# A change to a kernel

A Trainium2 kernel in Tile for eight cores. Each change is traced through the code before it is run; then its result is given, and at the end why.

## The inputs

From the reference program:

~~~python
kernel_name = 'mk_cond_seq_d1_seqx_r2_b22e02'
~~~

The reference program's inputs, by name, type and shape, before any split over the cores:

~~~text
x: bfloat16 [2, 2048, 576]
cond_1152: bfloat16 [2, 576]
L0_cond_W_qkv: bfloat16 [576, 1728]
L0_cond_b_qkv: bfloat16 [1728]
L0_cond_W_proj: bfloat16 [576, 576]
L0_cond_b_proj: bfloat16 [576]
L0_cond_W_fc1: bfloat16 [576, 2304]
L0_cond_b_fc1: bfloat16 [2304]
L0_cond_W_fc2: bfloat16 [2304, 576]
L0_cond_b_fc2: bfloat16 [576]
L0_cond_W_ada: bfloat16 [576, 3456]
L0_cond_b_ada: bfloat16 [3456]
~~~

## The kernel

This version passes the check below.

~~~python
import concourse.bass as bass
import concourse.tile as tile
from concourse import mybir
from concourse.masks import make_identity
from contextlib import ExitStack
BF = mybir.dt.bfloat16
F32 = mybir.dt.float32
ACT = mybir.ActivationFunctionType
ALU = mybir.AluOpType
B, L, C, H, D, FF = 2, 2048, 576, 16, 36, 2304
GROUPS = [list(range(8))]
KT = [(k * 128, min(128, C - k * 128)) for k in range(5)]
NS = 0.513
R = 64
EPS = 1e-6
def input_shard_spec():
    return {
        "x": (("core_a",), None, None),
        "cond_1152": (("core_a",), None),
    }
def kernel(tc, ins, outs):
    with ExitStack() as es:
        es.enter_context(tc.manual_schedule(engines={mybir.EngineType.PE, mybir.EngineType.Pool}))
        _body(tc, es, ins, outs)
class Misc:
    SWITCH = 218.0
    def __init__(self):
        self.tasks = []
        self.done = set()
        self.now = 0.0
        self.open = None
    def add(self, gen, tag=None, chain=None, cost=0.0, front=False):
        t = {"g": gen, "tag": tag, "chain": chain, "ready": 0.0, "cost": cost}
        if front:
            self.tasks.insert(front - 1, t)
        else:
            self.tasks.append(t)
    def left(self):
        return sum(max(0.0, t["cost"]) for t in self.tasks)
    def _pick(self, force):
        if self.open is not None:
            return self.open
        seen = set()
        best = None
        for t in self.tasks:
            if t["chain"] not in seen or t["chain"] is None:
                if t["ready"] <= self.now:
                    return t
                if best is None or t["ready"] < best["ready"]:
                    best = t
            seen.add(t["chain"])
        if force and best is not None:
            self.now = max(self.now, best["ready"])
            return best
        return None
    def step(self, force=False):
        t = self._pick(force)
        if t is None:
            return None
        try:
            v = next(t["g"])
        except StopIteration:
            self.tasks.remove(t)
            if t["tag"]:
                self.done.add(t["tag"])
            self.open = None
            return 0.0
        if isinstance(v, tuple):
            t["ready"] = self.now + v[1]
            self.open = None
            return 0.0
        self.open = t
        t["cost"] -= v
        self.now += v
        return v
    def run(self, budget):
        spent = 0.0
        while spent < budget:
            v = self.step()
            if v is None:
                break
            spent += v
        if spent:
            self.now += self.SWITCH
        return spent
    def need(self, tag):
        while tag not in self.done:
            assert self.step(force=True) is not None
    def seg(self, tag, n=1):
        t = next((t for t in self.tasks if t["tag"] == tag), None)
        while t is not None and n:
            v = next(t["g"], None)
            if v is None:
                self.tasks.remove(t)
                self.done.add(tag)
                return
            if isinstance(v, tuple):
                n -= 1
    def drain(self):
        while self.tasks:
            self.step(force=True)
def _body(tc, es, ins, outs):
    nc = tc.nc
    ec = es.enter_context
    x, cond, out = ins["x"], ins["cond_1152"], outs[0]
    w_qkv, b_qkv = ins["L0_cond_W_qkv"], ins["L0_cond_b_qkv"]
    w_proj, b_proj = ins["L0_cond_W_proj"], ins["L0_cond_b_proj"]
    w_fc1, b_fc1 = ins["L0_cond_W_fc1"], ins["L0_cond_b_fc1"]
    w_fc2, b_fc2 = ins["L0_cond_W_fc2"], ins["L0_cond_b_fc2"]
    w_ada, b_ada = ins["L0_cond_W_ada"], ins["L0_cond_b_ada"]
    cp = ec(tc.sbuf_pool(name="const", bufs=1))
    wk = ec(tc.sbuf_pool(name="work", bufs=2))
    ovA = ec(tc.sbuf_pool(name="ovA", bufs=1))
    ovB = ec(tc.sbuf_pool(name="ovB", bufs=1))
    ovX = ec(tc.sbuf_pool(name="ovX", bufs=1))
    psS = ec(tc.psum_pool(name="psS", bufs=2))
    psA = ec(tc.psum_pool(name="psA", bufs=1))
    psM = ec(tc.psum_pool(name="psM", bufs=2))
    def kn_aug(k):
        return 128 if k < 4 else 65
    def load_ktiled(dst, w, b, c0, c1, eng):
        eng.dma_start(out=dst[:, 0:4, :], in_=w[0:512, c0:c1].rearrange("(k p) c -> p k c", p=128))
        eng.dma_start(out=dst[0:64, 4, :], in_=w[512:576, c0:c1])
        eng.dma_start(out=dst[64:65, 4, :], in_=b[c0:c1].rearrange("(o c) -> o c", o=1))
    ET = mybir.EngineType
    start = ExitStack()
    start.enter_context(tc.manual_schedule(engines={ET.PE, ET.Pool, ET.DVE, ET.Activation, ET.SP}))
    ident = cp.tile([128, 128], BF, name="ident")
    make_identity(nc, ident[:])
    crow = cp.tile([1, C], BF, name="crow")
    nc.sync.dma_start(out=crow[:], in_=cond[:, :])
    wadaA = ovA.tile([128, 5, 2, C], BF, name="wadaA", offset=0)
    wadaB = ovB.tile([128, 5, 4, C], BF, name="wadaB", offset=0)
    def ada_w(kn, k, sec, c0, c1):
        return wadaA[0:kn, k, sec, c0:c1] if sec < 2 else wadaB[0:kn, k, sec - 2, c0:c1]
    xT = [cp.tile([128, 5, 512], BF, name=f"xT{rc}") for rc in range(4)]
    xr = [ovX.tile([128, 4, C], BF, name=f"xr{rc}", offset=4608 * rc) for rc in range(4)]
    def load_xr(rc, eng):
        eng.dma_start(out=xr[rc][:], in_=x[0, rc * 512:(rc + 1) * 512, :].rearrange("(t p) c -> p t c", p=128))
    def load_xT(rc, eng):
        rows = slice(rc * 512, (rc + 1) * 512)
        eng.dma_start_transpose(xT[rc][:, 0:4, :], x[0, rows, 0:512])
        eng.dma_start_transpose(xT[rc][:, 4:5, :], x[0, rows, 448:576])
    nc.sync.dma_start(out=xr[0][:, 0:2, :], in_=x[0, 0:256, :].rearrange("(t p) c -> p t c", p=128))
    wA = wadaA[:].rearrange("p k s c -> p k (s c)")
    nc.scalar.dma_start(out=wA[64:65, 4, :], in_=b_ada[0:1152].rearrange("(o c) -> o c", o=1))
    nc.scalar.dma_start(out=wA[0:64, 4, :], in_=w_ada[512:576, 0:1152])
    nc.scalar.dma_start(out=wA[:, 0:4, :], in_=w_ada[0:512, 0:1152].rearrange("(k p) c -> p k c", p=128))
    pid_s = nc.sync.partition_id()
    hg_s = nc.sync.snap(pid_s % 4)
    wraw = ovA.tile([128, 5, 3, 144], BF, name="wraw", offset=11520)
    braw = cp.tile([1, 3, 144], BF, name="braw")
    for s in range(3):
        c0 = hg_s * 144 + s * C
        nc.sync.dma_start(out=wraw[:, 0:4, s, :], in_=w_qkv[0:512, bass.ds(c0, 144)].rearrange("(k p) c -> p k c", p=128))
    nc.sync.dma_start(out=wraw[64:128, 4, :, :], in_=w_qkv[512:576, :].rearrange("p (s c) -> p s c", s=3)[:, :, bass.ds(hg_s * 144, 144)])
    nc.sync.dma_start(out=braw[:], in_=b_qkv[:].rearrange("(o s c) -> o s c", o=1, s=3)[:, :, bass.ds(hg_s * 144, 144)])
    pid_p = nc.gpsimd.partition_id()
    hg_p = nc.gpsimd.snap(pid_p % 4)
    zero = cp.tile([128, 512], BF, name="zero")
    nc.gpsimd.memset(zero[:], 0.0)
    onec = cp.tile([128, 1], BF, name="onec")
    nc.vector.memset(onec[:], 1.0)
    ones = cp.tile([1, 128], BF, name="ones")
    nc.vector.memset(ones[:], 1.0)
    twos = cp.tile([1, 64], BF, name="twos")
    nc.vector.memset(twos[:], 2.0)
    nhalf = cp.tile([128, 4], F32, name="nhalf")
    nc.vector.memset(nhalf[:], -0.5)
    wq = cp.tile([128, 5, 432], BF, name="wq")
    nc.vector.memset(wq[0:64, 4, :], 0.0)
    lcs = cp.tile([128, 4], BF, name="lcs")
    nc.vector.memset(lcs[:], -1.0)
    nc.vector.memset(lcs[:, 3:4], 0.0)
    lsh = cp.tile([128, 5, 4], BF, name="lsh")
    nc.vector.memset(lsh[:], 0.0)
    e3 = cp.tile([1, 4], BF, name="e3")
    nc.vector.memset(e3[:], 0.0)
    nc.vector.memset(e3[:, 3:4], 1.0)
    stg = [cp.tile([128, 8, 64], BF, name=f"stg{i}") for i in range(4)]
    for t in stg:
        nc.vector.memset(t[:, :, 36:64], 0.0)
        nc.vector.memset(t[:, 4:8, 36:37], 1.0)
    def pm():
        return psM.tile([128, 512], F32, name="pm", tag="pm")
    pc = pm()
    for k, (k0, kn) in enumerate(KT):
        nc.tensor.matmul(pc[0:kn, k:k + 1], crow[0:1, k0:k0 + kn], ones[0:1, 0:1], start=(k == 0), stop=True, skip_group_check=True)
    ccol = cp.tile([128, 5], F32, name="ccol")
    nc.vector.memset(ccol[:], 0.0)
    nc.vector.tensor_copy(ccol[:, 0:4], pc[:, 0:4])
    nc.vector.tensor_copy(ccol[0:64, 4:5], pc[0:64, 4:5])
    sg = cp.tile([128, 5], F32, name="sg")
    nc.scalar.activation(sg[:], ccol[:], ACT.Tanh, scale=0.5)
    for h in range(2):
        if h:
            nc.sync.dma_start(out=xr[0][:, 2:4, :], in_=x[0, 256:512, :].rearrange("(t p) c -> p t c", p=128))
        hs = slice(256 * h, 256 * h + 256)
        nc.sync.dma_start_transpose(xT[0][:, 0:4, hs], x[0, hs, 0:512])
        nc.sync.dma_start_transpose(xT[0][:, 4:5, hs], x[0, hs, 448:576])
    for rc in range(1, 4):
        load_xr(rc, nc.sync)
        load_xT(rc, nc.sync)
    nc.vector.tensor_scalar(sg[:], sg[:], 0.5, 0.5, ALU.mult, ALU.add)
    scol = cp.tile([128, 5], BF, name="scol")
    nc.vector.tensor_mul(scol[:], sg[:], ccol[:])
    nc.vector.memset(scol[64:65, 4:5], 1.0)
    nm2 = cp.tile([4, 1], F32, name="nm2")
    nc.vector.tensor_scalar(nm2[:], ident[0:4, 2:3], -1.0, None, ALU.mult)
    sbc = cp.tile([128, 5, 128], BF, name="sbc")
    v = cp.tile([128, 16, 4, 64], BF, name="v")
    nc.vector.memset(v[:, :, :, 36:64], 0.0)
    nc.vector.memset(v[:, :, :, 36:37], 1.0)
    def ada_cols(sec, tiles):
        pa = pm()
        for i, (j, o0, j0, jn) in enumerate(tiles):
            for k in range(5):
                nc.tensor.matmul(pa[o0:o0 + jn, j:j + 1], ada_w(kn_aug(k), k, sec, j0, j0 + jn), scol[0:kn_aug(k), k:k + 1],
                                 start=(i == 0 and k == 0), stop=(k == 4), skip_group_check=True)
        return pa
    MSA = [(k, 0, 128 * k, 128) for k in range(4)] + [(4, 64, 512, 64)]
    MLP = [(2 * b + h, 0, 288 * h + 128 * b, 128) for b in range(2) for h in range(2)] + [(4, 32 * h, 288 * h + 256, 32) for h in range(2)]
    aug = {}
    rsr = cp.tile([128, 16], F32, name="rsr")
    stt = {}
    def warm(n, late=False):
        pw = psA.tile([128, 512], F32, name="acc0") if late else psS.tile([128, 2, 512], F32, name="s")[:, 0, :]
        for _ in range(n):
            nc.tensor.matmul(pw[:, :], ident[:], zero[:], start=True, stop=True)
    mvs = {}
    junk = cp.tile([128, C], BF, name="junk")
    def mv_of(rc):
        if rc not in mvs:
            mvs[rc] = wk.tile([128, 4, 2], F32, name="mv1")
        return mvs[rc]
    def stats(rc, i0, i1):
        if rc not in stt:
            stt[rc] = wk.tile([128, 4, 12], F32, name="st1")
        for i in range(i0, i1):
            nc.vector.bn_stats(stt[rc][:, i, 0:6], xr[rc][:, i, 0:288])
            nc.vector.bn_stats(stt[rc][:, i, 6:12], xr[rc][:, i, 288:576])
    def aggr(rc, i0, i1):
        mv = mv_of(rc)
        for i in range(i0, i1):
            nc.vector.bn_aggr(mv[:, i, :], stt[rc][:, i, :])
    def stats_act(rc, i):
        mv = mv_of(rc)
        sm = wk.tile([128, 3], F32, name="sm")
        nc.scalar.activation(junk[:], xr[rc][:, i, :], ACT.Copy, accum_out=sm[:, 0:1])
        nc.scalar.activation(sm[:, 1:2], sm[:, 0:1], ACT.Copy, scale=-1.0 / C)
        nc.scalar.activation(mv[:, i, 0:1], sm[:, 0:1], ACT.Copy, scale=1.0 / C)
        nc.scalar.activation(junk[:], xr[rc][:, i, :], ACT.Square, bias=sm[:, 1:2], accum_out=sm[:, 2:3])
        nc.scalar.activation(mv[:, i, 1:2], sm[:, 2:3], ACT.Copy, scale=1.0 / C)
    ves = {}
    def stats_rs(rc, i0, i1):
        n = i1 - i0
        mv = mv_of(rc)
        ve = wk.tile([128, 4], F32, name="ve1")
        ves[rc] = ve
        nc.vector.tensor_scalar_add(ve[:, i0:i1], mv[:, i0:i1, 1], EPS)
        nc.gpsimd.tensor_tensor(rsr[:, 4 * rc + i0:4 * rc + i1], ve[:, i0:i1], nhalf[:, 0:n], ALU.pow)
        if (rc, i0) != (0, 2):
            aug[rc] = wk.tile([128, 4, 4], BF, name="aug")
        a = aug[rc]
        m = mv[:, i0:i1, 0:1]
        nc.vector.tensor_copy(a[:, i0:i1, 0:1], m)
        nc.vector.tensor_copy(a[:, i0:i1, 2:3], m)
        nc.vector.tensor_sub(a[:, i0:i1, 1:2], m, a[:, i0:i1, 0:1])
    def stats_std(rc, i0, i1):
        rs = rsr[:, 4 * rc + i0:4 * rc + i1]
        nc.vector.tensor_mul(aug[rc][:, i0:i1, 3:4], ves[rc][:, i0:i1].rearrange("p (a b) -> p a b", b=1), rs.rearrange("p (a b) -> p a b", b=1))
    def aug_rows(rc, i0, i1, e):
        pt = psM.tile([4, 4, 128], BF, name="pm", tag="pm")
        for i in range(i0, i1):
            nc.tensor.transpose(pt[:, i, :], aug[rc][:, i, :], ident[:])
        d = xT[rc][0:4, 4, 128 * i0:128 * i1], pt[:, i0:i1, :].rearrange("p a b -> p (a b)")
        if e == "a":
            nc.scalar.copy(*d)
        else:
            nc.vector.tensor_copy(*d)
    stats(0, 0, 2)
    aggr(0, 0, 2)
    stats_rs(0, 0, 2)
    stats_std(0, 0, 2)
    sc1 = cp.tile([128, 5], F32, name="sc1")
    warm(12)
    pa = ada_cols(1, MSA)
    nc.vector.tensor_scalar_add(sc1[:, 0:4], pa[:, 0:4], 1.0)
    nc.vector.tensor_scalar_add(sc1[64:128, 4:5], pa[64:128, 4:5], 1.0)
    pa = ada_cols(0, MSA)
    KR = [slice(0, 128)] * 4 + [slice(64, 128)]
    for k in (1, 3):
        nc.scalar.activation(wq[KR[k], k, :], wraw[KR[k], k, :, :].rearrange("p s c -> p (s c)"), ACT.Copy, scale=sc1[KR[k], k:k + 1])
    for k in (0, 2, 4):
        nc.vector.tensor_scalar(wq[KR[k], k, :], wraw[KR[k], k, :, :].rearrange("p s c -> p (s c)"), sc1[KR[k], k:k + 1], None, ALU.mult)
        if k == 0:
            nc.vector.tensor_copy(lsh[:, 0:4, 3], pa[:, 0:4])
            nc.vector.tensor_copy(lsh[64:128, 4, 3:4], pa[64:128, 4:5])
    warm(4)
    aug_rows(0, 0, 2, "a")
    pb = pm()
    nc.tensor.matmul(pb[0:4, 0:432], e3[:], braw[:].rearrange("p s c -> p (s c)"), start=True, stop=False)
    for k in range(5):
        nc.tensor.matmul(pb[0:4, 0:432], lsh[KR[k], k, :], wraw[KR[k], k, :, :].rearrange("p s c -> p (s c)"), start=False, stop=False)
    for i, k in enumerate((0, 1, 2, 3, 4)):
        nc.tensor.matmul(pb[0:4, 0:432], lcs[KR[k], :], wq[KR[k], k, :], start=False, stop=(i == 4))
    hi = cp.tile([4, 432], BF, name="hi")
    nc.vector.tensor_copy(hi[:], pb[0:4, 0:432])
    nc.vector.scalar_tensor_tensor(wq[0:4, 4, :], hi[:], nm2[:, 0:1], pb[0:4, 0:432], ALU.mult, ALU.add)
    load_ktiled(wadaB[:].rearrange("p k s c -> p k (s c)"), w_ada, b_ada, 1152, 3456, nc.sync)
    xown = cp.tile([128, 8, 288], BF, name="xown")
    wproj = cp.tile([128, 5, C], BF, name="wproj")
    load_ktiled(wproj, w_proj, b_proj, 0, C, nc.sync)
    w1 = cp.tile([128, 5, FF], BF, name="w1")
    for hf in range(2):
        nc.sync.dma_start(out=w1[:, hf:4:2, :], in_=w_fc1[288 * hf:288 * hf + 256, :].rearrange("(k p) c -> p k c", p=128))
        nc.sync.dma_start(out=w1[32 * hf:32 * hf + 32, 4, :], in_=w_fc1[288 * hf + 256:288 * hf + 288, :])
    nc.sync.dma_start(out=w1[64:65, 4, :], in_=b_fc1[:].rearrange("(o c) -> o c", o=1))
    w2 = cp.tile([128, 18, C], BF, name="w2")
    nc.sync.dma_start(out=w2[:], in_=w_fc2[:, :].rearrange("(k p) c -> p k c", p=128))
    b2 = cp.tile([1, C], BF, name="b2")
    nc.sync.dma_start(out=b2[:], in_=b_fc2[:].rearrange("(o c) -> o c", o=1))
    pid_v = nc.vector.partition_id()
    b2_v = nc.vector.snap((pid_v // 4) * 2)
    b4_v = nc.vector.snap((pid_v // 4) * 4)
    ot = [cp.tile([R, 640], BF, name=f"ot{i}") for i in range(2)]
    h2s = [cp.tile([128, 5, R], BF, name=f"h2{i}") for i in range(2)]
    flag = cp.tile([1, 1], mybir.dt.int32, name="flag")
    fl = cp.tile([128, 16], BF, name="fl")
    fla = cp.tile([128, 8, 16], BF, name="fla")
    qk = cp.tile([128, 4, L], BF, name="qk")
    def proj_mm(t, dst, c0, c1, k0, k1):
        rc, i = t // 4, t % 4
        for k in range(k0, k1):
            nc.tensor.matmul(dst, xT[rc][:, k, i * 128:(i + 1) * 128], wq[:, k, c0:c1], start=(k == 0), stop=(k == 4), skip_group_check=True)
    def heads(ap):
        return ap.rearrange("p (h d) -> p h d", d=36)
    def put_qk(t, ps, h0, h1):
        nc.vector.tensor_scalar(stg[t % 4][:, h0:h1, 0:36], heads(ps), rsr[:, t:t + 1], None, ALU.mult)
    def put_v(t, ps, e):
        if e == "a":
            nc.scalar.activation(v[:, t, :, 0:36], heads(ps), ACT.Copy, scale=rsr[:, t:t + 1])
        else:
            nc.vector.tensor_scalar(v[:, t, :, 0:36], heads(ps), rsr[:, t:t + 1], None, ALU.mult)
    def cols(ts, m0, m1):
        n = len(ts)
        ps = psM.tile([128, m1 - m0, n, 128], BF, name="pm", tag="pm")
        for i, t in enumerate(ts):
            for m in range(m0, m1):
                nc.tensor.transpose(ps[:, m - m0, i, :], stg[t % 4][:, 2 * m:2 * m + 2, :].rearrange("p a d -> p (a d)"), ident[:])
        nc.vector.tensor_copy(qk[:, m0:m1, ts[0] * 128:(ts[0] + n) * 128], ps[:].rearrange("p m i c -> p m (i c)"))
    def att_s(s, kt):
        st = psS.tile([128, 2, 2, 256], F32, name="s")
        for p in range(2):
            for a in range(2):
                for t in range(2):
                    k0 = kt * 128 + 64 * t
                    nc.tensor.matmul(st[64 * t:64 * t + 64, a, p, :], qk[64 * a:64 * a + 64, 2 + p, k0:k0 + 64], qk[64 * a:64 * a + 64, p, s * 256:(s + 1) * 256],
                                     start=(p == 0), stop=True, skip_group_check=True)
        pr = wk.tile([128, 2, 2, 256], BF, name="pr", bufs=5)
        nc.scalar.activation(pr[:], st[:], ACT.Exp, scale=1.0 / 6.0)
        return pr
    def att_v(pr, kt, acc):
        for p in range(2):
            for a in range(2):
                for t in range(2):
                    nc.tensor.matmul(acc[t][64 * a:64 * a + 64, p, :], v[64 * t:64 * t + 64, kt, 2 * p + a, :], pr[64 * t:64 * t + 64, a, p, :],
                                     start=(kt == 0 and p == 0), stop=(kt == 15), skip_group_check=True)
    def att_sum(acc):
        o = wk.tile([128, 2, 256], F32, name="o", bufs=1)
        nc.vector.tensor_copy(o[:], acc[0][:])
        ob = wk.tile([128, 2, 256], BF, name="ob")
        nc.vector.tensor_add(ob[:], o[:], acc[1][:])
        return ob
    send = [ovX.tile([R, 8, 144], BF, name=f"send{i}", offset=2304 * i) for i in range(2)]
    recv = [ovX.tile([R, 8, 144], BF, name=f"recv{i}", offset=4608 + 2304 * i) for i in range(2)]
    rall = cp.tile([128, 8, 8], F32, name="rall")
    def att_end(s, ob):
        sd = send[s % 2]
        if isinstance(ob, list):
            pt = psM.tile([128, 2, 2, 128], F32, name="pm", tag="pm")
            for i, o in enumerate(ob):
                for p in range(2):
                    for j in range(2):
                        nc.tensor.matmul(pt[:, j, p, :], o[:, p, 128 * j:128 * j + 128], ident[:], start=(i == p == j == 0), stop=(i == 1), skip_group_check=True)
        else:
            pt = psM.tile([128, 2, 2, 128], BF, name="pm", tag="pm")
            for p in range(2):
                for j in range(2):
                    nc.tensor.transpose(pt[:, j, p, :], ob[:, p, 128 * j:128 * j + 128], ident[:])
        pv = pt[:].rearrange("q j p (a d) -> q (j p a) d", d=64)
        r = rall[:, s, :].rearrange("q (h o) -> q h o", o=1)
        nc.vector.reciprocal(r, pv[:, :, 36:37])
        for hh in range(2):
            hs = slice(64 * hh, 64 * hh + 64)
            so = sd[:].rearrange("q (j o) c -> q j o c", o=2)[:, bass.ds(b2_v, 2), hh, :].rearrange("q j (h d) -> q j h d", d=36)
            nc.vector.tensor_tensor(so, pv[hs, :, 0:36].rearrange("q (j h) d -> q j h d", j=2),
                                    r[hs].rearrange("q (j h) o -> q j h o", j=2).to_broadcast([R, 2, 4, 36]), ALU.mult)
    def exchange(s):
        sd, rv = send[s % 2], recv[s % 2]
        with tc.collective(replica_groups=GROUPS, shared_outs=[rv[:]], sems=1) as cc:
            (sem,) = cc.sems
            inc = cc.remote_dma_broadcast_einops(rv[:], sd[:], remote_sem=sem, rearrange="R p S c -> S p R c")
            cc.wait_inc(sem, inc, acquire=[rv[:]])
    g1 = cp.tile([128, C], BF, name="g1")
    g2 = cp.tile([128, 288], F32, name="g2")
    sh2 = cp.tile([128, 5], F32, name="sh2")
    sc2 = cp.tile([128, 5], F32, name="sc2")
    def late_weights():
        nc.vector.tensor_copy(sbc[:], scol[:].rearrange("p (k o) -> p k o", o=1).to_broadcast([128, 5, 128]))
        for hf in range(2):
            cs = slice(hf * 288, (hf + 1) * 288)
            pg = pm()
            for k in range(5):
                kn = kn_aug(k)
                nc.tensor.matmul(pg[:, 0:288], sbc[0:kn, k, :], ada_w(kn, k, 2, cs.start, cs.stop), start=(k == 0), stop=(k == 4))
            nc.vector.tensor_copy(g1[:, cs], pg[:, 0:288])
            yield 5 * 288 * NS
        for sec, dst, one in ((4, sc2, 1.0), (3, sh2, 0.0)):
            pa = ada_cols(sec, MLP)
            nc.vector.tensor_scalar_add(dst[:, 0:4], pa[:, 0:4], one)
            nc.vector.tensor_scalar_add(dst[0:64, 4:5], pa[0:64, 4:5], one)
            yield 1400
        pg = pm()
        for k in range(5):
            kn = kn_aug(k)
            for hf in range(2):
                nc.tensor.matmul(pg[64 * hf:64 * hf + 64, 0:288], sbc[0:kn, k, 0:64], ada_w(kn, k, 5, 288 * hf, 288 * hf + 288),
                                 start=(k == 0), stop=(k == 4), skip_group_check=True)
        nc.vector.tensor_copy(g2[:], pg[:, 0:288])
        yield 5 * 288 * NS
        for k in range(5):
            kn = kn_aug(k)
            nc.vector.tensor_mul(wproj[0:kn, k, :], wproj[0:kn, k, :], g1[0:kn, :])
            yield 1.0
    state = {"tail": False}
    MLP_COST = 7400.0
    def mlp(c, tail):
        q0 = 256 * c
        yield ("gap", 2200.0 if tail else 6500.0)
        o_ = ot[c % 2]
        nc.vector.tensor_copy(o_[:, 0:576].rearrange("p (r c) -> p r c", c=144), recv[c % 2][:, bass.ds(b4_v, 4), :])
        pt = psM.tile([128, 5, R], BF, name="pm", tag="pm")
        for k in range(5):
            nc.tensor.transpose(pt[:, k, :], o_[:, k * 128:(k + 1) * 128], ident[0:R, 0:R])
        oT = wk.tile([128, 5, R], BF, name="oT")
        nc.vector.tensor_copy(oT[:], pt[:])
        x1 = ovA.tile([128, 288], F32, name=f"x1{c % 2}", offset=9216 + 1152 * (c % 2))
        st = wk.tile([128, 12], F32, name="st2")
        yield 200.0
        yield ("gap", 900.0)
        pp = pm()
        for k in range(5):
            kn = kn_aug(k)
            for hf in range(2):
                nc.tensor.matmul(pp[64 * hf:64 * hf + 64, 0:288], oT[0:kn, k, :], wproj[0:kn, k, 288 * hf:288 * hf + 288],
                                 start=(k == 0), stop=(k == 4), skip_group_check=True)
        nc.vector.tensor_add(x1[:], pp[:, 0:288], xown[:, c, :])
        nc.vector.bn_stats(st[:, 0:6], x1[:])
        nc.vector.tensor_copy(st[0:64, 6:12], st[64:128, 0:6])
        nc.vector.tensor_copy(st[64:128, 6:12], st[0:64, 0:6])
        mv = wk.tile([128, 2], F32, name="mv2")
        nc.vector.bn_aggr(mv[:], st[:])
        ve = wk.tile([128, 1], F32, name="ve2")
        nc.vector.tensor_scalar_add(ve[:], mv[:, 1:2], EPS)
        rs = wk.tile([128, 1], F32, name="rs2")
        nc.gpsimd.tensor_tensor(rs[:], ve[:], nhalf[:, 0:1], ALU.pow)
        xm = wk.tile([128, 288], BF, name="xm")
        nc.vector.tensor_scalar(xm[:], x1[:], mv[:, 0:1], rs[:, 0:1], ALU.subtract, ALU.mult)
        yield 5 * 288 * NS
        yield ("gap", 2600.0)
        pt = psM.tile([128, 3, 128], BF, name="pm", tag="pm")
        h2 = h2s[c % 2]
        for b in range(3):
            n = 32 if b == 2 else 128
            nc.tensor.transpose(pt[0:n, b, :], xm[:, 128 * b:128 * b + n], ident[:])
        for k in range(6):
            o0 = 32 if k == 5 else 0
            n = 128 if k < 4 else 32
            src = pt[0:n, k // 2, 64 * (k % 2):64 * (k % 2) + 64]
            j = min(k, 4)
            a = h2[o0:o0 + n, j, :], src, sc2[o0:o0 + n, j:j + 1], sh2[o0:o0 + n, j:j + 1]
            nc.vector.tensor_scalar(*a, ALU.mult, ALU.add)
        g = ovA.tile([128, 18, R], BF, name=f"g{c % 2}", offset=4608 * (c % 2))
        yield 200.0
        yield ("gap", 1100.0)
        tl = state["tail"]
        for f0, n in ((0, 6), (6, 6), (12, 6)):
            w = n * R
            pf = psS.tile([128, 2, 512], F32, name="s")[:, 0, :] if tl and f0 == 6 else pm()
            for i in range(n):
                for k in range(5):
                    kn = kn_aug(k)
                    nc.tensor.matmul(pf[:, i * R:(i + 1) * R], w1[0:kn, k, (f0 + i) * 128:(f0 + i + 1) * 128], h2[0:kn, k, :],
                                     start=(k == 0 and i == 0), stop=(k == 4), skip_group_check=True)
                if i % 2 and i < n - 1:
                    yield 350.0
            gd = g[:, f0:f0 + n, :].rearrange("p a b -> p (a b)")
            xb = wk.tile([128, 384], BF, name="xb")
            if tl:
                nc.scalar.activation(gd, pf[:, 0:w], ACT.Gelu_apprx_tanh)
            else:
                nc.vector.tensor_copy(xb[:], pf[:, 0:w])
                t = wk.tile([128, 384], BF, name="t")
                nc.vector.tensor_mul(t[:], xb[:], xb[:])
                nc.vector.tensor_scalar(t[:], t[:], 0.7978845608 * 0.044715, 0.7978845608, ALU.mult, ALU.add)
                nc.vector.tensor_mul(t[:], t[:], xb[:])
                th = wk.tile([128, 384], BF, name="th")
                nc.scalar.activation(th[:], t[:], ACT.Tanh)
                nc.vector.scalar_tensor_tensor(gd, th[:], 1.0, xb[:], ALU.add, ALU.mult)
            yield 350.0
            yield ("gap", 0.0)
        if tail:
            guard_reduce()
        yield ("gap", 1500.0)
        y = wk.tile([128, 288], BF, name="y")
        py = psS.tile([128, 2, 512], F32, name="s")[:, 0, :] if tl else pm()
        for k in range(18):
            for hf in range(2):
                nc.tensor.matmul(py[64 * hf:64 * hf + 64, 0:288], g[:, k, :], w2[:, k, hf * 288:(hf + 1) * 288], start=(k == 0), stop=False, skip_group_check=True)
            if k % 4 == 3:
                yield 4 * 288 * NS
                if tl:
                    yield ("gap", 0.0)
        for hf in range(2):
            nc.tensor.matmul(py[64 * hf:64 * hf + 64, 0:288], (ones if tl else twos)[:, 0:64], b2[:, hf * 288:(hf + 1) * 288], start=False, stop=True, skip_group_check=True)
        yt = wk.tile([128, 288], F32, name="yt")
        nc.vector.scalar_tensor_tensor(yt[:], py[:, 0:288], 1.0 if tl else 0.5, g2[:], ALU.mult, ALU.mult)
        nc.vector.tensor_add(y[:], yt[:], x1[:])
        yield 3 * 288 * NS
        ev = ovB.tile([128, 8, 288], BF, name=f"every{c % 2}", offset=4608 * (c % 2))
        with tc.collective(replica_groups=GROUPS, shared_outs=[ev[:]], sems=1) as cc:
            (sem,) = cc.sems
            inc = cc.remote_dma_broadcast_einops(ev[:], y[:], remote_sem=sem, repeat="R p c -> S p R c")
            cc.wait_inc(sem, inc, acquire=[ev[:]])
        for b in range(2):
            for hf in range(2):
                e = nc.scalar if tail and hf else nc.sync
                e.dma_start(out=out[b, q0:q0 + 256, hf * 288:(hf + 1) * 288].rearrange("(t p) f -> p t f", p=64),
                            in_=ev[64 * hf:64 * hf + 64, 4 * b:4 * b + 4, :])
    LO, HI = 1e-25, 1e25
    def guard_send():
        rr = rall[:].rearrange("q s h -> q (s h)")
        ok = wk.tile([128, 64], F32, name="ok", bufs=1)
        nc.vector.tensor_scalar(ok[:], rr, LO, None, ALU.is_ge)
        nc.vector.scalar_tensor_tensor(ok[:], rr, HI, ok[:], ALU.is_le, ALU.mult)
        okm = wk.tile([128, 1], F32, name="okm", bufs=1)
        nc.vector.tensor_reduce(okm[:], ok[:], mybir.AxisListType.X, ALU.min)
        nc.vector.tensor_copy(fl[:], okm[:].to_broadcast([128, 16]))
    def guard_reduce():
        m = wk.tile([128, 1], F32, name="flm", bufs=1)
        nc.vector.tensor_reduce(m[:], fla[:].rearrange("p r c -> p (r c)"), mybir.AxisListType.X, ALU.min)
        mb = wk.tile([128, 1], BF, name="flb", bufs=1)
        nc.vector.tensor_copy(mb[:], m[:])
        ps = pm()
        nc.tensor.matmul(ps[0:1, 0:1], mb[:], onec[:], start=True, stop=True)
        nc.vector.tensor_scalar(flag[:], ps[0:1, 0:1], 127.5, None, ALU.is_lt)
    def exchange_flags():
        with tc.collective(replica_groups=GROUPS, shared_outs=[fla[:]], sems=1) as cc:
            (sem,) = cc.sems
            inc = cc.remote_dma_broadcast_einops(fla[:], fl[:], remote_sem=sem, repeat="R p c -> S p R c")
            cc.wait_inc(sem, inc, acquire=[fla[:]])
    def again():
        mx = wk.tile([128, 4, 16, 2], F32, name="mx", bufs=1)
        for t in range(16):
            for h in range(4):
                a, p = h % 2, h // 2
                for c in range(2):
                    ps = psS.tile([128, 2, 512], F32, name="s")
                    for j in range(2):
                        k0 = 1024 * c + 512 * j
                        nc.tensor.matmul(ps[:, j, :], qk[64 * a:64 * a + 64, p, t * 128:(t + 1) * 128], qk[64 * a:64 * a + 64, 2 + p, k0:k0 + 512], start=True, stop=True)
                    nc.vector.tensor_reduce(mx[:, h, t, c:c + 1], ps[:].rearrange("p a b -> p (a b)"), mybir.AxisListType.X, ALU.max)
        nm = wk.tile([128, 4, 16], F32, name="nm", bufs=1)
        nc.vector.tensor_tensor(nm[:], mx[:, :, :, 0], mx[:, :, :, 1], ALU.max)
        nb = wk.tile([128, 64], BF, name="nb", bufs=1)
        nc.vector.tensor_scalar(nb[:], nm[:].rearrange("p a b -> p (a b)"), -1.0, None, ALU.mult)
        pt = psM.tile([64, 128], BF, name="pm", tag="pm")
        nc.tensor.transpose(pt[:], nb[:], ident[:])
        nT = wk.tile([64, 128], BF, name="nT", bufs=1)
        nc.vector.tensor_copy(nT[:], pt[:])
        for h in range(4):
            a, p = h % 2, h // 2
            nc.sync.dma_start(out=qk[64 * a + 36:64 * a + 37, p, :].rearrange("o (t l) -> o t l", l=128), in_=nT[16 * h:16 * h + 16, :])
        for s in range(8):
            acc = [psA.tile([128, 2, 256], F32, name=f"acc{t}") for t in range(2)]
            for kt in range(16):
                att_v(att_s(s, kt), kt, acc)
            att_end(s, att_sum(acc))
            exchange(s)
            for _ in mlp(s, False):
                pass
    M = Misc()
    def one(fn, cost):
        def gen():
            fn()
            yield cost
        return gen()
    def bank(i):
        return pm() if i < 2 else psA.tile([128, 512], F32, name=f"acc{i - 2}")
    banks = [bank(i) for i in range(4)]
    for t in range(2):
        proj_mm(t, banks[t][:, 0:432], 0, 432, 0, 4)
    stats(0, 2, 3)
    stats_act(0, 3)
    for t in range(2):
        proj_mm(t, banks[t][:, 0:432], 0, 432, 4, 5)
        put_qk(t, banks[t][:, 0:288], 0, 8)
    aggr(0, 2, 3)
    stats_rs(0, 2, 4)
    for t in range(2, 4):
        proj_mm(t, banks[t][:, 0:432], 0, 432, 0, 4)
    stats(1, 0, 1)
    stats_std(0, 2, 4)
    stats_act(1, 2)
    put_v(0, banks[0][:, 288:432], "a")
    put_v(1, banks[1][:, 288:432], "a")
    cols((0,), 0, 4)
    cols((1,), 0, 4)
    stats(1, 1, 2)
    aggr(1, 0, 2)
    stats_act(1, 3)
    aug_rows(0, 2, 4, "a")
    xq = x[0].rearrange("(c q) f -> q c f", c=8)
    for hf in range(2):
        nc.gpsimd.dma_start(out=xown[64 * hf:64 * hf + 64, :, :], in_=xq[bass.ds(hg_p * R, R), :, 288 * hf:288 * hf + 288])
    def first_rows():
        for t in range(2, 4):
            proj_mm(t, banks[t][:, 0:432], 0, 432, 4, 5)
            put_qk(t, banks[t][:, 0:288], 0, 8)
            put_v(t, banks[t][:, 288:432], "a")
        stats_rs(1, 0, 4)
        cols((2,), 0, 4)
        cols((3,), 0, 4)
        for t in send:
            nc.gpsimd.memset(t[:], 0.0)
    for t in ot:
        nc.vector.memset(t[:, 576:640], 0.0)
        nc.vector.memset(t[:, 576:577], 1.0)
    for t in h2s:
        nc.vector.memset(t[64:65, 4, :], 1.0)
    def kv_tile(t):
        if t % 4 == 0:
            stats_std(t // 4, 0, 4)
            aug_rows(t // 4, 0, 4, "v")
        ps = pm()
        proj_mm(t, ps[:, 0:288], 144, 432, 0, 4)
        proj_mm(t, ps[:, 0:288], 144, 432, 4, 5)
        put_qk(t, ps[:, 0:144], 4, 8)
        put_v(t, ps[:, 144:288], "v")
        rc, i = t // 4 + 1, t % 4
        if rc < 4:
            if i < 3:
                stats(rc, i, i + 1)
                aggr(rc, i, i + 1)
            else:
                stats_rs(rc, 0, 4)
            if i == 1:
                stats_act(rc, 3)
    def q_tiles(ts):
        def gen():
            ps = pm()
            for i, t in enumerate(ts):
                proj_mm(t, ps[:, 144 * i:144 * i + 144], 0, 144, 0, 5)
                yield 5 * 144 * NS
            for i, t in enumerate(ts):
                put_qk(t, ps[:, 144 * i:144 * i + 144], 0, 4)
            yield ("gap", 1200.0)
            cols(ts, 0, 2)
            yield 400.0
        return gen()
    M.add(one(first_rows, 1200.0), "t3", cost=1200)
    for t in range(4, 16, 2):
        if t > 4:
            M.add(one(lambda t=t: cols((t - 2, t - 1), 2, 4), 270.0), f"t{t - 1}", cost=270)
        for u in (t, t + 1):
            M.add(one(lambda u=u: kv_tile(u), 5 * 288 * NS), f"k{u}", cost=5 * 288 * NS)
    M.add(one(lambda: cols((14, 15), 2, 4), 270.0), "t15", cost=270)
    for t in range(2):
        M.done.add(f"t{t}")
    for t in range(4, 16, 3):
        M.add(q_tiles((t, t + 1, t + 2)), f"q{t}", chain="q", cost=1500)
    M.add(late_weights(), "late", cost=5500)
    def q_need(s):
        t = 2 * s + 1
        return f"q{4 + (t - 4) // 3 * 3}" if t >= 4 else f"t{t}"
    def share(per):
        avail, best = M.left(), None
        for s in range(max(0, (per - 4) // 8), 8):
            t = 8 * (s + 1) + 4
            if f"mlp{s}" in M.done or any(k["tag"] == f"mlp{s}" for k in M.tasks):
                continue
            if t > 63:
                break
            r = (avail - KEEP) / max(1, t - per)
            best = r if best is None else min(best, r)
            avail += MLP_COST
        r = (avail - TAIL) / (64 - per)
        return max(200.0, r if best is None else min(best, r))
    def beside(per, owed):
        if per < 6:
            return 0.0, owed
        rate = share(per)
        spent = M.run(rate + owed)
        return spent, max(-400.0, min(400.0, owed + rate - spent))
    TAIL, KEEP = 5000.0, 4000.0
    owed = 0.0
    pend, acc = [], None
    for per in range(64):
        if per % 8 == 0:
            M.need(q_need(per // 8))
        slots = [((2 * per + i) // 16, (2 * per + i) % 16) for i in range(2)]
        new = []
        for (s, kt) in slots:
            M.need(f"t{kt | 1}")
            new.append((s, kt, att_s(s, kt)))
        early = per >= 8 and pend and pend[0][1] == 0
        if early:
            spent, owed = beside(per, owed)
        for (s, kt, pr) in pend:
            if kt == 0:
                acc = [psA.tile([128, 2, 256], F32, name=f"acc{t}") for t in range(2)]
            att_v(pr, kt, acc)
            if kt == 15:
                ob = att_sum(acc)
                def fin(s=s, ob=ob):
                    yield ("gap", 1500.0)
                    att_end(s, ob)
                    yield 300.0
                    exchange(s)
                    M.add(mlp(s, False), f"mlp{s}", chain=f"mlp{s % 2}", cost=MLP_COST)
                M.add(fin(), chain="end", cost=300, front=1)
        pend = new
        M.now += 1050.0
        if per < 8:
            M.need(f"t{min(15, 2 * per + 3)}")
            if 0 < per < 6:
                M.need(f"k{2 * per + 5}")
            if per == 5:
                start.close()
        if not early:
            spent, owed = beside(per, owed)
        M.now += max(0.0, 760.0 - spent)
    for (s, kt, pr) in pend:
        att_v(pr, kt, acc)
    state["tail"] = True
    ob = [wk.tile([128, 2, 256], BF, name="ob") for _ in range(2)]
    nc.vector.tensor_copy(ob[0][:], acc[0][:])
    nc.scalar.copy(ob[1][:], acc[1][:])
    gd = wk.tile([1, 4], BF, name="gd", bufs=1)
    nc.scalar.activation(gd[:], ob[1][0:1, 0, 0:4], ACT.Gelu_apprx_tanh)
    M.run(800.0)
    att_end(7, ob)
    exchange(7)
    guard_send()
    exchange_flags()
    M.add(mlp(7, True), "mlp7")
    M.seg("mlp7")
    warm(5, True)
    M.seg("mlp6")
    warm(5, True)
    M.seg("mlp7")
    M.seg("mlp6")
    M.seg("mlp7")
    M.seg("mlp6", 5)
    M.seg("mlp7")
    M.seg("mlp6", 9)
    M.seg("mlp7", 99)
    M.drain()
    bad = nc.values_load(flag[0:1, 0:1], min_val=0, max_val=1)
    with tc.If(bad > 0):
        again()
~~~

## The check

Each version is built for the chip and then run in the instruction-level simulator with its race detector on. The run must end, and the outputs must be finite and agree with the reference within bounds. A version can fail by a data race, a semaphore race, a deadlock, NaN or inf, wrong values, a read of memory that it has not written, or a refusal by the build. The simulator fills memory that was never written with NaN and refuses most reads of bytes that still belong to an earlier tile. Tile gives a tile its slot at its first write; tiles of one tag take their slots in the order in which the code first writes them, while other ready work may be reordered; a deadlock over slots is found when the kernel is built.

## Change 1, to the kernel above

~~~diff
--- before.py
+++ after.py
@@ -434,12 +434,28 @@
             nc.vector.tensor_mul(wproj[0:kn, k, :], wproj[0:kn, k, :], g1[0:kn, :])
             yield 1.0
     state = {"tail": False}
+    later, mid = [], []
+    def later_act():
+        for t in later:
+            next(t)
+            mid.append(t)
+        later.clear()
+    def later_vec():
+        for t in mid:
+            next(t)
+        mid.clear()
+    def flush():
+        later_vec()
+        later_act()
+        later_vec()
     MLP_COST = 7400.0
     def mlp(c, tail):
         q0 = 256 * c
-        yield ("gap", 2200.0 if tail else 6500.0)
+        yield ("gap", 2200.0 if tail else 6000.0)
         o_ = ot[c % 2]
         nc.vector.tensor_copy(o_[:, 0:576].rearrange("p (r c) -> p r c", c=144), recv[c % 2][:, bass.ds(b4_v, 4), :])
+        yield 1.0
+        yield ("gap", 500.0)
         pt = psM.tile([128, 5, R], BF, name="pm", tag="pm")
         for k in range(5):
             nc.tensor.transpose(pt[:, k, :], o_[:, k * 128:(k + 1) * 128], ident[0:R, 0:R])
@@ -448,7 +464,7 @@
         x1 = ovA.tile([128, 288], F32, name=f"x1{c % 2}", offset=9216 + 1152 * (c % 2))
         st = wk.tile([128, 12], F32, name="st2")
         yield 200.0
-        yield ("gap", 900.0)
+        yield ("gap", 700.0)
         pp = pm()
         for k in range(5):
             kn = kn_aug(k)
@@ -465,10 +481,12 @@
         nc.vector.tensor_scalar_add(ve[:], mv[:, 1:2], EPS)
         rs = wk.tile([128, 1], F32, name="rs2")
         nc.gpsimd.tensor_tensor(rs[:], ve[:], nhalf[:, 0:1], ALU.pow)
+        yield 5 * 288 * NS
+        yield ("gap", 2000.0)
         xm = wk.tile([128, 288], BF, name="xm")
         nc.vector.tensor_scalar(xm[:], x1[:], mv[:, 0:1], rs[:, 0:1], ALU.subtract, ALU.mult)
-        yield 5 * 288 * NS
-        yield ("gap", 2600.0)
+        yield 1.0
+        yield ("gap", 600.0)
         pt = psM.tile([128, 3, 128], BF, name="pm", tag="pm")
         h2 = h2s[c % 2]
         for b in range(3):
@@ -483,7 +501,7 @@
             nc.vector.tensor_scalar(*a, ALU.mult, ALU.add)
         g = ovA.tile([128, 18, R], BF, name=f"g{c % 2}", offset=4608 * (c % 2))
         yield 200.0
-        yield ("gap", 1100.0)
+        yield ("gap", 1500.0)
         tl = state["tail"]
         for f0, n in ((0, 6), (6, 6), (12, 6)):
             w = n * R
@@ -505,14 +523,20 @@
                 nc.vector.tensor_mul(t[:], xb[:], xb[:])
                 nc.vector.tensor_scalar(t[:], t[:], 0.7978845608 * 0.044715, 0.7978845608, ALU.mult, ALU.add)
                 nc.vector.tensor_mul(t[:], t[:], xb[:])
-                th = wk.tile([128, 384], BF, name="th")
-                nc.scalar.activation(th[:], t[:], ACT.Tanh)
-                nc.vector.scalar_tensor_tensor(gd, th[:], 1.0, xb[:], ALU.add, ALU.mult)
+                def gelu(gd=gd, t=t, xb=xb):
+                    th = wk.tile([128, 384], BF, name="th")
+                    nc.scalar.activation(th[:], t[:], ACT.Tanh)
+                    yield
+                    nc.vector.scalar_tensor_tensor(gd, th[:], 1.0, xb[:], ALU.add, ALU.mult)
+                    yield
+                later.append(gelu())
             yield 350.0
             yield ("gap", 0.0)
         if tail:
             guard_reduce()
-        yield ("gap", 1500.0)
+        yield ("gap", 1000.0 if tl else 3000.0)
+        if not tl:
+            flush()
         y = wk.tile([128, 288], BF, name="y")
         py = psS.tile([128, 2, 512], F32, name="s")[:, 0, :] if tl else pm()
         for k in range(18):
@@ -714,6 +738,8 @@
         for (s, kt) in slots:
             M.need(f"t{kt | 1}")
             new.append((s, kt, att_s(s, kt)))
+            if kt % 2 == 0:
+                later_act()
         early = per >= 8 and pend and pend[0][1] == 0
         if early:
             spent, owed = beside(per, owed)
@@ -736,13 +762,13 @@
             M.need(f"t{min(15, 2 * per + 3)}")
             if 0 < per < 6:
                 M.need(f"k{2 * per + 5}")
-            if per == 5:
-                start.close()
         if not early:
             spent, owed = beside(per, owed)
+        later_vec()
         M.now += max(0.0, 760.0 - spent)
     for (s, kt, pr) in pend:
         att_v(pr, kt, acc)
+    flush()
     state["tail"] = True
     ob = [wk.tile([128, 2, 256], BF, name="ob") for _ in range(2)]
     nc.vector.tensor_copy(ob[0][:], acc[0][:])
@@ -759,14 +785,18 @@
     warm(5, True)
     M.seg("mlp6")
     warm(5, True)
+    M.seg("mlp7", 2)
+    M.seg("mlp6")
     M.seg("mlp7")
     M.seg("mlp6")
+    M.seg("mlp6")
     M.seg("mlp7")
-    M.seg("mlp6", 5)
+    M.seg("mlp6", 3)
     M.seg("mlp7")
     M.seg("mlp6", 9)
     M.seg("mlp7", 99)
     M.drain()
+    start.close()
     bad = nc.values_load(flag[0:1, 0:1], min_val=0, max_val=1)
     with tc.If(bad > 0):
         again()
~~~

### Trace

1. Inventory in diff order.
- `later`, `mid`, `later_act`, `later_vec`, `flush`: queues of generators, touching tags `xb`, `t`, `th` and tiles `g0`/`g1`.
- `mlp`: new yields after the `o_` copy, after the `pow` and after `xm`; gaps changed. `mv2`, `rs2` and `ot` now live across gaps.
- The non-tail gelu becomes a two-step generator (Tanh, then `scalar_tensor_tensor` into `gd`).
- `flush()` comes before fc2 when `not tl`.
- Main loop: `later_act()` after the even-`kt` `att_s`, `later_vec()` at the end of each period, `flush()` before the tail.
- `start.close()` moves from `per == 5` to after `M.drain()`, so DVE, Activation and SP stay in program order. The tail `seg` order changes.

2. Does program order on five engines create a wait cycle by itself? An instruction that waits only on instructions written earlier cannot close a cycle. The one exception is a tile whose slot is released by an instruction written later. The deferred gelu moves a reader past later allocations, so `xb`, `t` and `th` (all in `wk`, bufs=2) must be counted.

3. Chunk trace. Each FF chunk has n=6: yields of 350 at i=1 and i=3, then the `xb` copy, the `t` chain, the append and a yield of 350. Copies are therefore at least three 350-steps apart. `xb` of chunk 0 is last read by its `scalar_tensor_tensor`, emitted by `later_vec` at the end of period P+1 if the copy was in P. Chunk 2's `xb` copy takes chunk 0's slot. If it is written in P+1's `beside`, DVE stands at a copy whose slot is freed by a later DVE instruction: a deadlock. Counting copy 0 as step 1, copy 2 is step 7, so the question is whether two consecutive runs can hold 7 steps from copy 0.

4. Middle of the loop. When copy 0 is the first step of a run, the previous run stopped mid-chunk with the task open, so `owed` <= 0. Seven steps then need 2100 < 2*rate + owed, a rate above 1050. At per 28 with about 10000 left: s=3 gives (10000-4000)/8 = 750, s=6 gives 28200/32 = 881, the tail term 34600/36 = 961; the minimum is 750. With 14000 left the minimum is about 1006. If an idle run left `owed` = 400, the FF start is also in that run, so copy 0 is step 3 of about 4, and the two runs hold at most 5 steps from it. The middle closes on `best = min(best, r)`.

5. Two MLPs interleaved share these tags. The `("gap", 0.0)` after a chunk can switch tasks, but the next chunk of either still spends two 350-steps before its copy. Spacing is unchanged.

6. End of the loop. Once `mlp6` is in `M.tasks` (about per 57 or 58), s=6 is skipped and s=7 breaks, leaving (left-5000)/(64-per). With mlp5 at 5000 this gives (12400-5000)/6 = 1233, and with 5850 about 1375. Rates above 1050 do occur. mlp5 declares 7400 and has spent 200+739+200+2 = 1141 before FF, so copy 0 comes at 5559 left and copy 2 at 3459. A hit needs mlp5 near 5559 to 6000 when the acceleration begins, with 2100 spent over two periods.

7. Where is mlp5 then? It is added about per 49 or 50, and its gaps before FF sum to 6000+500+700+2000+600+1500 = 11300, about five periods of 2200, so FF starts about per 55 or 56. From there s=6 holds the rate at (left-4000)/(60-per): at per 56 with 5550 left, 1550/4 = 387. So copy 0 tends to fall before the acceleration and copy 2 more than one period after. The margin is a matter of the task clock and is not fully closed by hand.

8. `t` and `th`. `t` is freed by the Tanh emitted by `later_act` inside the `slots` loop, ahead of either `beside`, so it is looser than `xb`. A run holds at most two copies, so `later_act` allocates at most two `th`, which fits bufs=2.

9. Could `M.need` run extra chunks before `later_act`? The q tasks lead the list and cost 6000; they end before `mlp0` starts FF. The later q needs return at once.

10. Is `g` complete before fc2? `flush()` runs the pending vector steps, then the Tanhs, then their vector steps, before `py` reads `g[:, k, :]`. For a tail MLP `tl` is true and Gelu writes `gd` inline. Each generator binds `gd=gd, t=t, xb=xb`, so no late binding arises.

11. Does mlp6 begin FF with `tl` false and then run three chunks under `seg` with no `later_act`? It is added near per 57 or 58 and needs at least 11300 of gaps, beyond per 63. `tl` is therefore read after `state["tail"] = True`. `again()` also sees it true, so nothing is queued there.

12. Longer lives. `mv2`, `rs2` and `xm` cross gaps, but chains `mlp{s % 2}` leave at most two MLPs in flight, matching bufs=2. `ot` and `recv` are indexed by c%2, and `exchange(s+2)` is 16 periods on. Every `pt` is still allocated and consumed in one step.

13. Tail segments. `py` holds a psS slot across gaps for `tl`, and the middle chunk of the other MLP takes the second: two of two. Both `py` together also fit. `pf` on `pm` is held only within an open chunk, one of two. `guard_reduce` follows `exchange_flags` as before.

14. The new instructions use operand forms already legal: Tanh from SBUF bf16, and `scalar_tensor_tensor` with `th` and `xb` on equal partitions. DVE after ACT on `th` and ACT after DVE on `t` are ordered by Tile's dependencies.

15. Weighing. No certain fault was found. The riskiest new access is chunk 2's `xb` copy ahead of chunk 0's deferred reader, which would be a build-time deadlock. It is held off by the 350-step spacing and the `share` minimum, with a thin margin only around per 58 to 60. The forecast is a pass, with deadlock as the alternative.

Verdict before the run: it passes the check (chance of passing: 72 in 100).

### Result

The version deadlocked.

~~~text
concourse.bass_interp.DeadlockException: Deadlock detected!
Tile xb_2352 (needed by I-2353, InstTensorCopy from kernel.py::521) is waiting for a slot of tag 'xb' (without tag= or offset=, a tile's tag is its name) of pool 'work' (bufs=2); all of that tag's slots are held by xb_2237, xb_2315.
Tile s_2453 (needed by I-2454, InstMatmult from kernel.py::358) is waiting for a slot of tag 's' (without tag= or offset=, a tile's tag is its name) of pool 'psS' (bufs=2); all of that tag's slots are held by s_2374, s_2440.
If the tiles on a line above must be live at the same time, raise bufs= for their tag or give some of them another tag.
Core 0, ins I-2355, InstTensorTensor from kernel.py::523 deadlocked waiting for instruction I-2353, InstTensorCopy from kernel.py::521 to complete in instruction I-2355
Core 0, ins I-2356, InstTensorScalarPtr from kernel.py::524 deadlocked waiting for instruction I-2355, InstTensorTensor from kernel.py::523 to complete in instruction I-2356
Core 0, ins I-2357, InstTensorTensor from kernel.py::525 deadlocked waiting for instruction I-2356, InstTensorScalarPtr from kernel.py::524 to complete in instruction I-2357
Core 0, ins I-2357, InstTensorTensor from kernel.py::525 deadlocked waiting for instruction I-2353, InstTensorCopy from kernel.py::521 to complete in instruction I-2357
Core 0, ins I-2358, InstTensorScalarPtr from kernel.py::530 deadlocked waiting for instruction I-2357, InstTensorTensor from kernel.py::525 to start in instruction I-2358
Core 0, ins I-2373, InstActivation from kernel.py::528 deadlocked waiting for instruction I-2357, InstTensorTensor from kernel.py::525 to complete in instruction I-2373
Core 0, ins I-2384, InstActivation from kernel.py::361 deadlocked waiting for instruction I-2373, InstActivation from kernel.py::528 to start in instruction I-2384
Core 0, ins I-2433, InstTensorCopy from kernel.py::521 deadlocked waiting for instruction I-2353, InstTensorCopy from kernel.py::521 to start in instruction I-2433
[cut]
~~~

## Trying a fix

Step 3 found this order. Copy I-2353 needs a third `xb` slot while xb_2237 and xb_2315 await deferred readers. The reader I-2358 stands behind it on the ordered vector queue. Blocked Tanh I-2373 then holds exp I-2384, which keeps s_2374 from s_2453.

~~~diff
--- before.py
+++ after.py
@@ -515,4 +515,8 @@
                     yield 350.0
             gd = g[:, f0:f0 + n, :].rearrange("p a b -> p (a b)")
+            if not tl and len(later) + len(mid) > 1:
+                later_vec()
+                if len(later) > 1:
+                    flush()
             xb = wk.tile([128, 384], BF, name="xb")
             if tl:
~~~

Before a third copy, at most one gelu stays pending, so `xb`, `t` and `th` never need more than two slots, however the task clock or two MLPs fall. No SBUF is added, and an early Tanh waits only on instructions written before it. The psS wait should vanish as a consequence. The remaining risk is a hidden fault: `mlp5` unfinished at the tail because of the longer gaps, or a conflict in the new `seg` order. Chance of passing: 77 in 100.

The patched version deadlocked.

~~~text
concourse.bass_interp.DeadlockException: Deadlock detected!
Tile x11_4641 (needed by I-4664, InstTensorTensor from kernel.py::474) is waiting for a slot of tag 'offset=10368 bytes=1152 bufs=1 align_bytes=32' of pool 'ovA' (bufs=1); all of that tag's slots are held by x11_4368.
If the tiles on a line above must be live at the same time, raise bufs= for their tag or give some of them another tag.
If tiles on the same bytes must be live at the same time, give one of them other bytes, for example with offset= or a larger ring window.
Core 0, ins I-4665, InstBNStats from kernel.py::475 deadlocked waiting for instruction I-4664, InstTensorTensor from kernel.py::474 to complete in instruction I-4665
Core 0, ins I-4666, InstTensorCopy from kernel.py::476 deadlocked waiting for instruction I-4665, InstBNStats from kernel.py::475 to complete in instruction I-4666
[cut]
~~~

### A second try, on top of the first

The first fault is gone: no `xb` wait shows, and another one that it hid appears. I-4664 is `mlp7`'s `nc.vector.tensor_add(x1[:], ...)`; x11_4641 wants the bytes of x11_4368, which at this point is likely `mlp5`'s. The change splits steps and raises the summed gaps of a loop MLP from 12300 to 14300, so `mlp5` is still in M.tasks after `M.run(800.0)`. `mlp7` has no chain, and `seg` ignores chains, so its `x1` write precedes `mlp5`'s last read, `nc.vector.tensor_add(y[:], yt[:], x1[:])`, on the ordered vector queue. The repair must finish the older user of each buffer before `exchange(7)`. `seg("mlp6")` has the same slip towards `mlp4`, so both are finished; `seg` advances only the named task and leaves `mlp6` where it is.

~~~diff
--- before.py
+++ after.py
@@ -781,4 +781,6 @@
     nc.scalar.activation(gd[:], ob[1][0:1, 0, 0:4], ACT.Gelu_apprx_tanh)
     M.run(800.0)
+    M.seg("mlp4", 99)
+    M.seg("mlp5", 99)
     att_end(7, ob)
     exchange(7)
~~~

All of `mlp5`'s reads now precede the first instruction of `mlp7`, so `x1`, `g`, `ot` and `h2` of that parity are free in order. A task already finished makes `seg` a no-op. `mlp6` has 14 gaps and 16 segments, so it ends even if unstarted, and `drain` finds no task behind a stale `M.open`. At most two MLPs stay in flight. What remains is an unseen slot conflict in the tail. Chance of passing: 80 in 100.

The patched version passed the check.

The run confirms that bounding the pending gelus and finishing the older MLPs before `exchange(7)` let the check pass; it was not run on a chip. It does not prove `M.seg("mlp4", 99)` or the inner `flush()` needed. "from 12300" is wrong: the old gaps sum to 12600. The patch cures both faults for the check and gives up `mlp5`'s overlap with `att_end(7)` and `mlp7`. A chain added in `M.add(mlp(7, True), "mlp7")` would not mend it alone, because `seg` ignores chains. The try's "must finish the older user of each buffer before `exchange(7)`" is stricter than this fault needs: for `x1`, `mlp5`'s last read has to be written before `mlp7`'s first write of `x1`.

## Why change 1 failed

The messages show the deciding rule: an instruction must not wait for a slot whose last reader stands later on the same in-order queue. Before, the gelu's reader stood inside its own chunk, and DVE was released at `per == 5`.

The second fault follows from how Tile treats tiles placed by offset: where they overlap, their first writes keep program order, each waiting for the last use of the earlier tile on its bytes. `mlp7`'s write of `x1` stood ahead of `mlp5`'s last read on the ordered vector queue.

On a chip. The build stops while the instructions are being ordered, so no program exists and nothing reaches a chip.

The trace in hindsight. Step 3 stated the real mechanism. Step 4 went wrong: "The middle closes on `best = min(best, r)`." It fed in 10000 or 14000 left without deriving either, although 14000 already gave about 1006 against a threshold of 1050. `left()` also counts MLPs queued behind their chain. With 17800 left at per 26 and `mlp2` queued, the terms are 1380, 1178, 1100, 1059 and 1116, so the minimum passes 1050. The 17800 is an assumed backlog, neither derived nor run; it shows only that the minimum does not bound the rate below 1050.

Step 5's spacing was right, but it did not add the two overlapping MLPs' backlog to the rate. Step 6 put the danger near per 58; the low ids make a mid-loop place likely instead. Step 7 admitted an open margin and step 15 still forecast a pass. Steps 7 and 11 also disagree: step 7 makes 11300 of gaps about five periods, which from per 57 or 58 ends near per 62 or 63, yet step 11 puts it beyond per 63.

Step 12 was too strong: `chains mlp{s % 2}` do not bind mlp7, which `M.add(mlp(7, True), "mlp7")` adds without a chain, and `seg` ignores chains. The second run ended in that gap, and the patched version passed with `M.seg("mlp5", 99)` ahead of it. Step 13 walked the tail segments without asking whether mlp5 had finished.

To carry over. When a tile's last reader is deferred past later allocations of its tag on an in-order engine, count that tile together with the most later ones of its tag that the task scheduler can place before that reader, from its largest backlog rather than a typical one. If that exceeds `bufs` and, for every tile holding a slot of the tag, the last reader stands behind the write that needs the extra slot, or waits on something behind it, the build deadlocks. Where gaps grow, check also that each task's last use of shared placed bytes is written before the next user's first write of them, above all where a task is stepped outside its chain.
